# A change to a kernel

A Trainium2 kernel in Tile for eight cores. Each change is traced through the code before it is run; then its result is given, and at the end why.

## The inputs

From the reference program:

~~~python
kernel_name = 'mk_vit_tower_d1_tok_img1024_r4_0c5a11'
~~~

The reference program's inputs, by name, type and shape, before any split over the cores:

~~~text
x: bfloat16 [16, 3, 96, 96]
L0_tok_weight: bfloat16 [256, 768]
L0_tok_class_token: bfloat16 [1, 1, 256]
L0_tok_pos_embedding: bfloat16 [1, 1, 256]
L0_attn_Wqkv: bfloat16 [256, 768]
L0_attn_Wout: bfloat16 [256, 256]
L0_attn_bout: bfloat16 [256]
L0_ffn_w_q: bfloat16 [256, 512]
L0_ffn_w_k: bfloat16 [256, 512]
L0_ffn_w_gate: bfloat16 [256, 64]
L0_ffn_value_experts: bfloat16 [8, 8, 256, 64]
L0_ffn_output_experts: bfloat16 [8, 8, 64, 256]
~~~

## The kernel

This version passes the check below.

~~~python
import numpy as np
import ml_dtypes
from concourse import bass, mybir
from concourse.libnrt import PhysicalAddress, get_dma_mask_from_physical, logical_to_physical_core_id
BF = mybir.dt.bfloat16
F32 = mybir.dt.float32
ALU = mybir.AluOpType
ACT = mybir.ActivationFunctionType
AX = mybir.AxisListType
NEG = -1.0e30
MAGIC = 12582912.0
P = 37
T = 74
def input_shard_spec():
    return {"x": (("core_a", "core_b", "hbm"), None, None, None)}
def _consts():
    bf = ml_dtypes.bfloat16
    def pack(items):
        cols, parts, off = {}, [], 0
        for name, a in items:
            full = np.zeros((128, a.shape[1]), np.float32)
            full[: a.shape[0]] = a
            cols[name] = (off, a.shape[0], a.shape[1])
            off += a.shape[1]
            parts.append(full)
        return np.concatenate(parts, 1).astype(bf), cols
    perm = np.zeros((72, 72))
    for b in range(2):
        for c in range(3):
            for h in range(6):
                for s in range(2):
                    perm[b * 36 + c * 12 + h * 2 + s, (c * 2 + s) * 12 + b * 6 + h] = 1
    a_items = [("perm", perm), ("eye6", np.eye(6)), ("ident", np.eye(128))]
    i2 = np.zeros((P, 128))
    i2[:, :P] = np.eye(P)
    i2[:, 64 : 64 + P] = np.eye(P)
    k = np.arange(P)
    onesb = np.zeros((128, 128))
    onesb[:P, :P] = 1
    onesb[64 : 64 + P, 64 : 64 + P] = 1
    i2x = np.zeros((128, P))
    i2x[:P] = np.eye(P)
    i2x[64 : 64 + P] = np.eye(P)
    swp = np.zeros((128, 128))
    for r in range(128):
        swp[r ^ 1, r] = 1
    sel = np.zeros((2, 128, 128))
    for u in range(2):
        for q in range(128):
            sel[u, 2 * (q % 64) + u, q] = 1
    l2 = np.zeros((2, T))
    l2[0] = 1
    l2[1, 0] = 1
    l2[1, P] = 1
    b_items = [
        ("i2", i2),
        ("mkq", np.where(k[:, None] > k[None, :], NEG, 0.0)),
        ("mqk", np.where(k[None, :] > k[:, None], NEG, 0.0)),
        ("onesb", onesb),
        ("i2x", i2x),
        ("swp", swp),
        ("sel0", sel[0]),
        ("sel1", sel[1]),
        ("l2", l2),
        ("rev", np.tile(8.0 - np.arange(8), (128, 1))),
    ]
    ca, acols = pack(a_items)
    i = np.arange(8, dtype=np.float32)
    theta = np.power(np.float32(10000.0), np.float32(-2.0) * (i - np.float32(1.0)) / np.float32(16)).astype(np.float32)
    ang = np.arange(P, dtype=np.float32)[:, None] * theta[None, :]
    cos, sin = np.cos(ang), np.sin(ang)
    r = np.arange(128)
    pair = (r % 16) // 2
    sgn = np.where(r % 2 == 0, -1.0, 1.0)
    ct = np.tile(cos[:, pair].T, (1, 2))
    st = np.tile((sin[:, pair] * sgn[None, :]).T, (1, 2))
    cs = np.where((r % 32 < 16)[:, None], ct, st)
    cb, bcols = pack(b_items + [("ct", ct), ("st", st), ("cs", cs)])
    return ca, acols, cb, bcols
def kernel(tc, ins, outs):
    nc = tc.nc
    ca_np, acols, cb_np, bcols = _consts()
    ca_d = nc.inline_tensor(ca_np, name="ca_const")
    cb_d = nc.inline_tensor(cb_np, name="cb_const")
    x = ins["x"]
    with (
        tc.sbuf_pool(name="sb", bufs=1) as sb,
        tc.psum_pool(name="ps", bufs=1) as pp,
    ):
      with tc.manual_schedule():
        def ps(name, shape, bank, dt=F32):
            return pp.tile(shape, dt, name=name, offset=bank * 2048)
        def st(name, shape, dt=BF):
            return sb.tile(shape, dt, name=name)
        mm = nc.tensor.matmul
        V_ = nc.vector
        S_ = nc.scalar
        G_ = nc.gpsimd
        X = st("X", [72, 768])
        CA = st("CA", list(ca_np.shape))
        W = st("W", [128, 2, 768])
        Wqkv = st("Wqkv", [128, 2, 768])
        R2 = st("R2", [2, 256])
        CB = st("CB", list(cb_np.shape))
        Wo = st("Wo", [128, 5, 256])
        WoC = st("WoC", [128, 5, 256])
        Wg = st("Wg", [128, 2, 64])
        Wq = st("Wq", [128, 2, 512])
        Wk = st("Wk", [128, 2, 512])
        V = st("V", [128, 4, 8, 4, 64])
        V2 = st("V2", [128, 4, 4, 4, 128])
        O = st("O", [128, 32, 256])
        every = st("every", [T, 7, 256])
        S_.preload_act_table_set("natural_log_exp_and_others")
        dma = nc.sync.dma_start
        tw = ins["L0_tok_weight"].rearrange("(c p) n -> p c n", c=2)
        wor = ins["L0_attn_Wout"].rearrange("(c j r) n -> j r c n", j=4, r=16)
        vr = ins["L0_ffn_value_experts"].rearrange("e h (p c) k -> e p h (c k)", c=4)
        orr = ins["L0_ffn_output_experts"].rearrange("e (g h) k d -> g (h k) e d", h=2)
        Ov = O[:].rearrange("p (g e) d -> p g e d", g=4)
        pc = lambda n: ins[n].rearrange("(p c) n -> p c n", c=2)
        def load_v(e):
            dma(out=V[64 * (e % 2) : 64 * (e % 2) + 64, e // 2].rearrange("p h c k -> p h (c k)"), in_=vr[e])
        def load_wo(j):
            dma(out=Wo[32 * j : 32 * j + 16, 0:4], in_=wor[j])
        dma(out=X[:], in_=x.rearrange("b c (h s p) w -> (b c h s) (p w)", s=2, p=8))
        S_.dma_start(out=CA[:], in_=ca_d[:, :])
        dma(out=W[:, 0], in_=tw[:, 0])
        S_.dma_start(out=W[:, 1], in_=tw[:, 1])
        wz = st("wz", [128, 512])
        V_.memset(wz[:, 0:256].bitcast(F32), 0.0)
        V_.memset(wz[:, 256:512].bitcast(F32), 0.0)
        onef = st("onef", [128, 128], F32)
        G_.memset(onef[:], 1.0)
        ones = st("ones", [128, 128])
        G_.memset(ones[:], 1.0)
        oneb = st("oneb", [128, 128])
        G_.memset(oneb[:], 1.0 / 256)
        noneb = st("noneb", [128, 128])
        G_.memset(noneb[:], -1.0 / 256)
        tpb = st("tpb", [128, 2, T])
        G_.memset(tpb[:].rearrange("p c (b t) -> p c b t", b=2)[:, :, :, 0:1], 0.0)
        eps6 = st("eps6", [128, 2], F32)
        G_.memset(eps6[:, 0:1], 1e-6)
        G_.memset(eps6[:, 1:2], 1e-5)
        xTs, sqs = [], []
        for i in range(2):
            xT = st(f"xT{i}", [128, 2, 2, 64])
            G_.memset(xT[:, :, :, 36:64].bitcast(F32), 0.0)
            xTs.append(xT)
            sqs.append(st(f"sq{i}", [128, 2, 2, 64]))
        v1 = st("v1", [128, 272])
        G_.memset(v1[:, 256:272], 0.0)
        G_.memset(Wo[:].bitcast(F32), 0.0)
        dma(out=Wqkv[:], in_=pc("L0_attn_Wqkv"))
        dma(out=CB[:], in_=cb_d[:, :])
        dma(out=R2[0:1, :], in_=ins["L0_tok_pos_embedding"][0])
        dma(out=R2[1:2, :], in_=ins["L0_tok_class_token"][0])
        dma(out=Wq[:], in_=pc("L0_ffn_w_q"))
        load_wo(0)
        load_wo(1)
        dma(out=Wk[:], in_=pc("L0_ffn_w_k"))
        load_wo(2)
        load_wo(3)
        dma(out=Wo[0:1, 4], in_=ins["L0_attn_bout"].rearrange("(o n) -> o n", o=1))
        load_v(0)
        dma(out=Wg[:], in_=pc("L0_ffn_w_gate"))
        for e in range(1, 8):
            load_v(e)
        for g in range(4):
            dma(out=Ov[:, g], in_=orr[g])
        def ca(name, rows=None, hi=None):
            o, r, n = acols[name]
            return CA[0 : (rows or r), o : o + (hi or n)]
        def cb(name, rows=None):
            o, r, n = bcols[name]
            return CB[0 : (rows or r), o : o + n]
        ident = ca("ident")
        warm = ps("warm", [128, 512], 5)
        def fill(n, cols=512):
            for _ in range(n):
                mm(warm[:, 0:cols], lhsT=wz[:, 0:128], rhs=wz[:, 0:cols], start=True, stop=True)
        A = st("A", [72, 6])
        X2 = st("X2", [72, 6, 128])
        Xw = X[:].rearrange("r (p w q) -> r w p q", p=8, w=6)
        X2w = X2[:].rearrange("r w (p q) -> r w p q", p=8)
        V_.tensor_reduce(out=A[:], in_=Xw, axis=AX.XY, op=ALU.max, apply_absolute_value=True)
        S_.copy(out=X2w[:, 0:4], in_=Xw[:, 0:4])
        G_.tensor_copy(out=X2w[:, 4:6], in_=Xw[:, 4:6])
        idp = st("idp", [128, 64, 2])
        o = acols["ident"][0]
        for u in range(2):
            r = slice(64 * u, 64 * u + 64)
            G_.tensor_copy(out=idp[r], in_=CA[r, o + 64 * u : o + 64 * u + 64].unsqueeze(2).broadcast_to([64, 64, 2]))
        psA = ps("psA", [6, 72], 3, BF)
        psX = ps("psX", [128, 6, 72], 2, BF)
        psU = ps("psU", [128, 1], 6)
        psW = [ps("psW0", [128, 3, 256], 0, BF), ps("psW1", [128, 3, 256], 1, BF)]
        psB = ps("psB", [128, 2, 6, 12], 4)
        WA = st("WA", [128, 2, 768])
        U16 = mybir.dt.uint16
        def wabs(c):
            V_.tensor_scalar(out=WA[:, c].bitcast(U16), in0=W[:, c].bitcast(U16), scalar1=0x7FFF, scalar2=None, op0=ALU.bitwise_and)
        def wsum(c):
            for g in range(6):
                mm(psU[:], lhsT=WA[:, c, g * 128 : g * 128 + 128], rhs=ones[:, 0:1], start=(c == 0 and g == 0), stop=(c == 1 and g == 5))
        def wtrans(c, gs):
            for g in gs:
                ch, s = g // 2, g % 2
                src = W[:, c, s * 384 : (s + 1) * 384].rearrange("o (n t) -> o t n", t=3)[:, ch]
                nc.tensor.transpose(out=psW[g // 3][:, g % 3, c * 128 : (c + 1) * 128], in_=src, identity=ident)
        fill(6)
        fill(1, 128)
        nc.tensor.transpose(out=psA[:], in_=A[:], identity=ca("perm"))
        for w in range(6):
            nc.tensor.transpose(out=psX[:, w], in_=X2[:, w], identity=ca("perm"))
        wabs(0)
        wtrans(0, range(6))
        M = st("M", [6, 12])
        V_.tensor_reduce(out=M[:], in_=psA[:].rearrange("w (g n) -> w n g", g=6), axis=AX.X, op=ALU.max)
        XS = st("XS", [128, 6, 72])
        S_.copy(out=XS[:], in_=psX[:])
        XTs = st("XTs", [128, 6, 72])
        Ms = st("Ms", [6, 2, 12], F32)
        V_.tensor_scalar(out=Ms[:, 1], in0=M[:], scalar1=1e-8, scalar2=1.0 / 127.0, op0=ALU.max, op1=ALU.mult)
        wabs(1)
        V_.reciprocal(out=Ms[:, 0], in_=Ms[:, 1])
        D = st("D", [6, 2, 6, 12], F32)
        def dexp(u, eng):
            eng.tensor_tensor(
                out=D[:, u], in0=Ms[:, u].unsqueeze(1).broadcast_to([6, 6, 12]),
                in1=ca("eye6").unsqueeze(2).broadcast_to([6, 6, 12]), op=ALU.mult,
            )
        def bcast(u):
            mm(psB[:, u].rearrange("p w n -> p (w n)"), lhsT=onef[0:6, :], rhs=D[:, u].rearrange("r w n -> r (w n)"), start=True, stop=True)
        dexp(0, V_)
        dexp(1, G_)
        V_.tensor_tensor(out=XTs[:], in0=XS[:], in1=XS[:], op=ALU.mult)
        wsum(0)
        wsum(1)
        bcast(0)
        asum = st("asum", [128, 1], F32)
        V_.tensor_copy(out=asum[:], in_=psU[:])
        MS = ps("MS", [128, 512], 2)
        psM2 = MS[:, 0:72]
        psS = ps("psS", [128, 1], 3)[:]
        wtrans(1, range(3))
        mm(psS, lhsT=onef[:], rhs=asum[:], start=True, stop=True)
        wtrans(1, range(3, 6))
        for g in range(6):
            mm(psM2.rearrange("p (w n) -> p w n", w=6), lhsT=ones[:], rhs=XTs[:].rearrange("p w (g n) -> p g w n", g=6)[:, g], start=(g == 0), stop=(g == 5))
        r0 = st("r0", [128, 72], F32)
        th = st("th", [128, 3], F32)
        nw = 1.0 / (256 * 768)
        U32 = mybir.dt.uint32
        Y = st("Y", [128, 6, 72], F32)
        V_.tensor_tensor(
            out=Y[:].rearrange("p g (n w) -> p w g n", w=6),
            in0=XS[:].rearrange("p w (g n) -> p w g n", g=6),
            in1=psB[:, 0].unsqueeze(2).broadcast_to([128, 6, 6, 12]),
            op=ALU.mult,
        )
        V_.tensor_scalar(out=th[:, 0:1], in0=psS, scalar1=0.5 * nw, scalar2=0.5e-5, op0=ALU.mult, op1=ALU.max)
        V_.tensor_scalar(out=th[:, 1:2], in0=psS, scalar1=-0.5 * nw, scalar2=-0.5e-5, op0=ALU.mult, op1=ALU.min)
        V_.tensor_scalar(out=th[:, 2:3], in0=psS, scalar1=0.5 * nw, scalar2=0.5e-5, op0=ALU.mult, op1=ALU.max)
        V_.tensor_scalar(out=th[:, 0:2].bitcast(U32), in0=th[:, 0:2].bitcast(U32), scalar1=1, scalar2=None, op0=ALU.bitwise_or)
        V_.tensor_scalar(out=Y[:], in0=Y[:], scalar1=MAGIC, scalar2=MAGIC - 128.0, op0=ALU.add, op1=ALU.max)
        XTq = st("XTq", [128, 6, 72])
        V_.tensor_scalar(out=XTq[:], in0=Y[:], scalar1=MAGIC + 127.0, scalar2=MAGIC, op0=ALU.min, op1=ALU.subtract)
        WT = st("WT", [128, 3, 256])
        G1 = st("G1", [128, 6, 256])
        G2 = st("G2", [128, 6, 256])
        S_.copy(out=WT[:], in_=psW[0][:])
        S_.activation(out=G1[:, 3:5], in_=psW[1][:, 0:2], func=ACT.Sign, bias=th[:, 1:2])
        S_.activation(out=r0[:], in_=psM2, func=ACT.Ln, scale=1.0 / 768.0, bias=eps6[:, 0:1])
        S_.activation(out=G2[:, 3:5], in_=psW[1][:, 0:2], func=ACT.Sign, bias=th[:, 0:1])
        S_.activation(out=r0[:], in_=r0[:], func=ACT.Exp, scale=-0.5)
        fill(4)
        bcast(1)
        psC = ps("psC", [128, 2, T], 3)
        for c in range(2):
            mm(psC[:, c], lhsT=R2[:].rearrange("r (o c) -> r c o", c=2)[:, c], rhs=cb("l2"), start=True, stop=True)
        hb = st("hb", [128, 2, T])
        h1 = st("h1", [128, 2, T], F32)
        psP = ps("psP", [128, 2, 512], 6)
        def tproj(G, gs, first=False, last=False):
            for g in gs:
                for c in range(2):
                    mm(psP[:, c, 0:72], lhsT=G[:, g].rearrange("p (o c) -> p c o", c=2)[:, c], rhs=XTq[:, g],
                       start=(first and g == gs[0]), stop=(last and g == gs[-1]))
        fill(2)
        V_.tensor_scalar(out=G1[:, 0:3], in0=WT[:], scalar1=th[:, 0:1], scalar2=2.0, op0=ALU.is_gt, op1=ALU.mult)
        V_.tensor_scalar(out=G2[:, 0:3], in0=WT[:], scalar1=th[:, 1:2], scalar2=-2.0, op0=ALU.is_lt, op1=ALU.mult)
        V_.tensor_scalar(out=G1[:, 5], in0=psW[1][:, 2], scalar1=th[:, 0:1], scalar2=2.0, op0=ALU.is_gt, op1=ALU.mult)
        V_.tensor_scalar(out=G2[:, 5], in0=psW[1][:, 2], scalar1=th[:, 1:2], scalar2=-2.0, op0=ALU.is_lt, op1=ALU.mult)
        tproj(G1, (0, 1, 2), first=True)
        tproj(G1, (3, 4))
        tproj(G2, (0, 1, 2))
        tproj(G1, (5,))
        tproj(G2, (3, 4))
        tproj(G2, (5,), last=True)
        S_.copy(out=hb[:], in_=psC[:])
        dq = st("dq", [128, 72], F32)
        V_.scalar_tensor_tensor(
            out=dq[:].rearrange("p (n w) -> p w n", w=6), in0=psB[:, 1], scalar=th[:, 2:3],
            in1=r0[:].rearrange("p (w n) -> p w n", w=6), op0=ALU.mult, op1=ALU.mult,
        )
        psm0 = ps("psm0", [128, 2, 512], 0)
        for c in range(2):
            mm(psm0[:, c, 0:T], lhsT=R2[:].rearrange("r (o c) -> r c o", c=2)[:, c], rhs=cb("l2"), start=True, stop=False)
            for c2 in range(2):
                mm(psm0[:, c, 0:T], lhsT=noneb[:], rhs=hb[:, c2], start=False, stop=False)
        pv = lambda t: t[:].rearrange("p c (b t) -> p c b t", b=2)[:, :, :, 1:P]
        dqv = dq[:].rearrange("p (b t) -> p b t", b=2).unsqueeze(1).broadcast_to([128, 2, 2, 36])
        pPv = psP[:, :, 0:72].rearrange("p c (b t) -> p c b t", b=2)
        for c in range(2):
            V_.tensor_tensor(out=pv(tpb)[:, c], in0=pPv[:, c], in1=dqv[:, c], op=ALU.mult)
        V_.tensor_copy(out=h1[:], in_=psC[:])
        for c2 in range(2):
            for c in range(2):
                mm(psm0[:, c, 0:T], lhsT=noneb[:], rhs=tpb[:, c2], start=False, stop=(c2 == 1))
        WX = [st(f"WX{i}", [128, 2, 4, 4, 32]) for i in range(2)]
        def pad(dst, half, src_off, swap):
            d = dst[:].rearrange("p c m j (f r) -> p c f (m j) r", f=2)[:, :, half]
            w = Wqkv[:, :, src_off : src_off + 256].rearrange("p c (h r) -> p c h r", h=16)
            if not swap:
                G_.tensor_copy(out=d, in_=w)
            else:
                d = d.rearrange("p c h (i t) -> p c t h i", t=2)
                w = w.rearrange("p c h (i t) -> p c t h i", t=2)
                for c in range(2):
                    for t in range(2):
                        G_.tensor_copy(out=d[:, c, t], in_=w[:, c, 1 - t])
        pad(WX[1], 0, 256, False)
        pad(WX[1], 1, 256, False)
        pad(WX[0], 0, 0, False)
        pad(WX[0], 1, 0, True)
        Z = st("Z", [128, 64, 64])
        G_.tensor_copy(out=Z[:].bitcast(F32), in_=idp[:].bitcast(F32).broadcast_to([128, 64, 32]))
        gv = st("gv", [128, 32, 2, 64])
        G_.memset(gv[:].rearrange("p i b t -> p (i b) t")[:, :, 36:64].bitcast(F32), 0.0)
        def v2_copy(aa):
            for a in aa:
                for u in range(2):
                    G_.tensor_copy(
                        out=V2[:, a].bitcast(F32).rearrange("p c f (u k) -> p c f u k", u=2)[:, :, :, u],
                        in_=V[:, a].bitcast(F32).rearrange("p (c u) f k -> p c u f k", u=2)[:, :, u],
                    )
        v2_copy((0,))
        wom = st("wom", [128, 5], F32)
        junk = st("junk", [128, 256])
        for m in range(5):
            S_.activation(out=junk[:], in_=Wo[:, m], func=ACT.Copy, scale=1.0 / 256, accum_out=wom[:, m : m + 1])
        def center_wo(ms):
            for m in ms:
                V_.tensor_scalar(out=WoC[:, m], in0=Wo[:, m], scalar1=wom[:, m : m + 1], scalar2=None, op0=ALU.subtract)
        def ln_center(a, b, i):
            V_.tensor_tensor(out=xTs[i][:, :, :, 0:P], in0=a, in1=b, op=ALU.add)
            V_.tensor_tensor(out=sqs[i][:], in0=xTs[i][:], in1=xTs[i][:], op=ALU.mult)
        def ln_var(i, bank):
            sq = sqs[i]
            psv = ps(f"psvr{i}", [128, T + 1], bank)
            for c in range(2):
                mm(psv[:, 0:T].rearrange("p (b t) -> p b t", b=2), lhsT=oneb[:], rhs=sq[:, c, :, 0:P], start=(c == 0), stop=(c == 1))
            for c in range(2):
                mm(psv[:, T : T + 1], lhsT=sq[:, c].rearrange("p b t -> p (b t)"), rhs=oneb[:, 0:1], start=(c == 0), stop=(c == 1))
            return psv
        def ln_rstd(psv, i):
            rs = st(f"rs{i}", [128, T + 1], F32)
            S_.activation(out=rs[:], in_=psv[:], func=ACT.Ln, bias=eps6[:, 1:2])
            S_.activation(out=rs[:], in_=rs[:], func=ACT.Exp, scale=-0.5)
            return rs
        bt4 = lambda ap: ap.rearrange("p c (b t) -> p c b t", b=2)
        fill(1)
        ln_center(bt4(psm0[:, :, 0:T]), bt4(tpb[:]), 0)
        tp = st("tp", [128, 2, 72], F32)
        V_.tensor_tensor(out=tp[:], in0=psP[:, :, 0:72], in1=dq[:].unsqueeze(1).broadcast_to([128, 2, 72]), op=ALU.mult)
        xT = xTs[0]
        xTf = [xT[:, c].rearrange("p b t -> p (b t)") for c in range(2)]
        xTt = [xT[:, c, :, 0:P] for c in range(2)]
        fl = lambda t: t[:].rearrange("p m b t -> p m (b t)")
        psK = ps("psK", [128, 4, T], 2)
        psQ = ps("psQ", [128, 4, T], 3)
        psKs = ps("psKs", [128, 4, T], 4)
        def proj(dst, lhs, rhs):
            for m in range(4):
                for c in range(2):
                    mm(dst[:, m].rearrange("p (b t) -> p b t", b=2), lhsT=lhs(m, c), rhs=rhs[c], start=(c == 0), stop=(c == 1))
        wx = lambda W_: (lambda m, c: W_[:, c, m].rearrange("p j r -> p (j r)"))
        proj(psK, wx(WX[1]), xTt)
        psvr0 = ln_var(0, 0)
        proj(psQ, wx(WX[0]), xTt)
        qu = st("qu", [128, 4, 2, P])
        ku = st("ku", [128, 4, 2, P])
        qr = st("qr", [128, 4, 2, P])
        kr = st("kr", [128, 4, 2, P])
        m1 = st("m1", [128, 4, 2, P])
        m2 = st("m2", [128, 4, 2, P])
        r25 = st("r25", [128, 1], F32)
        tab = lambda n: cb(n).unsqueeze(1).broadcast_to([128, 4, T])
        V_.tensor_copy(out=fl(ku), in_=psK[:])
        rs = ln_rstd(psvr0, 0)
        mm(psKs[:], lhsT=cb("swp"), rhs=fl(ku), start=True, stop=True)
        V_.tensor_tensor(out=fl(m1), in0=fl(ku), in1=tab("ct"), op=ALU.mult)
        V_.tensor_tensor(out=fl(qu), in0=psQ[:], in1=rs[:, 0:T].unsqueeze(1).broadcast_to([128, 4, T]), op=ALU.mult)
        V_.tensor_scalar(out=r25[:], in0=rs[:, T : T + 1], scalar1=0.25, scalar2=None, op0=ALU.mult)
        G_.tensor_tensor(out=fl(qr), in0=fl(qu), in1=tab("cs"), op=ALU.mult)
        v2_copy((1, 2, 3))
        V_.tensor_tensor(out=fl(m2), in0=psKs[:], in1=tab("st"), op=ALU.mult)
        V_.tensor_tensor(out=kr[:], in0=m1[:], in1=m2[:], op=ALU.add)
        zer = wz[:, 0:148].rearrange("p (m n) -> p m n", m=4)
        mask = cb("mkq", rows=128).unsqueeze(1).broadcast_to([128, 4, P])
        def pair(name, bank):
            t = ps(name, [128, 2, 512], bank)
            return t, [t[:, i, 0:148].rearrange("p (m n) -> p m n", m=4) for i in range(2)]
        def init(tv, rhs):
            for v in tv:
                mm(v, lhsT=cb("i2", rows=128), rhs=rhs, start=True, stop=False, skip_group_check=True)
        def scores(tvs, q, k, K, js):
            for c in range(4):
                for j, tv in zip(js, tvs):
                    for b in range(2):
                        mm(tv[b * 64 : b * 64 + P, c], lhsT=k[32 * j : 32 * j + K, c, b], rhs=q[32 * j : 32 * j + K, c, b],
                           start=False, stop=(c == 3 and b == 1), skip_group_check=True)
        def expo(e, i, t):
            S_.activation(out=e[:, 2 * i : 2 * i + 2].rearrange("p j m n -> p j (m n)"), in_=t[:, :, 0:148], func=ACT.Exp, scale=r25[:])
        eu = st("eu", [128, 4, 4, P])
        er = st("er", [128, 4, 4, P])
        suA, suAv = pair("suA", 6)
        suB, suBv = pair("suB", 0)
        init(suAv, zer)
        init(suBv, zer)
        fill(1)
        scores(suAv + suBv, qu, ku, 16, range(4))
        expo(eu, 0, suA)
        expo(eu, 1, suB)
        fill(1)
        psV = ps("psV", [128, 256], 4)
        for c in range(2):
            mm(psV[:], lhsT=xTf[c], rhs=Wqkv[:, c, 512:768], start=(c == 0), stop=(c == 1))
        srA, srAv = pair("srA", 2)
        init(srAv, mask)
        scores(srAv, qr, kr, 32, (0, 1))
        expo(er, 0, srA)
        V_.tensor_scalar(out=v1[:, 0:256], in0=psV[:], scalar1=rs[:, T : T + 1], scalar2=None, op0=ALU.mult)
        srB, srBv = pair("srB", 6)
        init(srBv, mask)
        scores(srBv, qr, kr, 32, (2, 3))
        expo(er, 1, srB)
        center_wo(range(5))
        V_.tensor_tensor(out=pv(h1), in0=tp[:].rearrange("p c (b t) -> p c b t", b=2), in1=pv(h1), op=ALU.add)
        psD = ps("psD", [128, 2, 512], 0)
        fill(1)
        for j in range(4):
            for b in range(2):
                r = slice(b * 64, b * 64 + P)
                mm(psD[32 * j : 32 * j + 32, b, 0:148], lhsT=ones[r, 0:32], rhs=eu[r, j].rearrange("p m n -> p (m n)"), start=True, stop=True, skip_group_check=True)
        rd = st("rd", [128, 2, 148], F32)
        S_.activation(out=rd[:], in_=psD[:, :, 0:148], func=ACT.Ln)
        S_.activation(out=rd[:], in_=rd[:], func=ACT.Exp, scale=-1.0)
        psY = ps("psY", [128, 2, 512], 2)
        fill(1)
        for j2 in range(2):
            for c in range(4):
                for j in (2 * j2, 2 * j2 + 1):
                    for b in range(2):
                        r = slice(b * 64, b * 64 + P)
                        hd = 4 * c + j
                        mm(psY[32 * j : 32 * j + 32, b, c * P : c * P + P], lhsT=v1[r, 16 * hd : 16 * hd + 32], rhs=er[r, j, c], start=True, stop=True, skip_group_check=True)
        yT = st("yT", [128, 4, 2, P])
        V_.tensor_tensor(
            out=yT[:].rearrange("p c b t -> p b c t"), in0=psY[:, :, 0:148].rearrange("p b (c t) -> p b c t", c=4),
            in1=rd[:].rearrange("p b (c t) -> p b c t", c=4), op=ALU.mult,
        )
        psO = ps("psO", [128, 2, 512], 6)
        psOr = ps("psOr", [128, 2, T], 5)
        def outproj(dst, W_):
            for c in range(2):
                lhs = lambda m: W_[:, m].rearrange("p (o c) -> p c o", c=2)[:, c]
                mm(dst[:, c, 0:T], lhsT=lhs(4), rhs=ones[:, 0:T], start=True, stop=False)
                for m in range(4):
                    mm(dst[:, c, 0:T], lhsT=lhs(m), rhs=yT[:, m].rearrange("p b t -> p (b t)"), start=False, stop=(m == 3))
        fill(3)
        outproj(psO, WoC)
        outproj(psOr, Wo)
        orr_sb = st("orr_sb", [128, 2, T], F32)
        h2 = st("h2", [128, 2, T], F32)
        ln_center(bt4(psO[:, :, 0:T]), xTs[0][:, :, :, 0:P], 1)
        x2 = xTs[1]
        x2f = [x2[:, c].rearrange("p b t -> p (b t)") for c in range(2)]
        x2t = [x2[:, c, :, 0:P] for c in range(2)]
        psG = ps("psG", [128, 8, 8], 4)
        psq = ps("psq", [128, 4, T], 2)
        psk = ps("psk", [128, 4, T], 3)
        psx = ps("psx", [128, 4, T], 0)
        for c in range(2):
            mm(psG[:], lhsT=x2f[c], rhs=Wg[:, c], start=(c == 0), stop=(c == 1))
        for f in range(4):
            mm(psx[:, f].rearrange("p (b t) -> p b t", b=2), lhsT=cb(f"sel{f // 2}"), rhs=x2t[f % 2], start=True, stop=True)
        psvr1 = ln_var(1, 1)
        proj(psq, lambda m, c: Wq[:, c, m * 128 : (m + 1) * 128], x2t)
        proj(psk, lambda m, c: Wk[:, c, m * 128 : (m + 1) * 128], x2t)
        x4 = st("x4", [128, 4, T])
        rs2 = st("rs2", [128, T + 1], F32)
        S_.copy(out=x4[:], in_=psx[:])
        S_.activation(out=rs2[:], in_=psvr1[:], func=ACT.Ln, bias=eps6[:, 1:2])
        S_.activation(out=rs2[:], in_=rs2[:], func=ACT.Exp, scale=-0.5)
        ml = st("ml", [128, 8], F32)
        eq = st("eq", [128, 8, 8], F32)
        key = st("key", [128, 8, 8], F32)
        m8 = st("m8", [128, 8], F32)
        ge = st("ge", [128, 8], F32)
        gm = st("gm", [128, 4, 8, 2])
        q2 = st("q2", [128, 4, 2, P])
        k2 = st("k2", [128, 4, 2, P])
        rb = rs2[:, 0:T].unsqueeze(1).broadcast_to([128, 4, T])
        V_.tensor_reduce(out=ml[:], in_=psG[:], axis=AX.X, op=ALU.max, negate=True)
        V_.tensor_tensor(out=eq[:], in0=psG[:], in1=ml[:].unsqueeze(2).broadcast_to([128, 8, 8]), op=ALU.add)
        V_.scalar_tensor_tensor(out=key[:], in0=eq[:], scalar=0.0, in1=cb("rev").unsqueeze(1).broadcast_to([128, 8, 8]), op0=ALU.is_ge, op1=ALU.mult)
        V_.tensor_reduce(out=m8[:], in_=key[:], axis=AX.X, op=ALU.max)
        V_.tensor_tensor(out=eq[:], in0=key[:], in1=m8[:].unsqueeze(2).broadcast_to([128, 8, 8]), op=ALU.is_equal)
        S_.activation(out=ge[:], in_=ml[:], func=ACT.Exp, scale=rs2[:, T : T + 1])
        V_.tensor_tensor(out=fl(q2)[:, 0:2], in0=psq[:, 0:2], in1=rb[:, 0:2], op=ALU.mult)
        V_.tensor_scalar(out=ge[:], in0=ge[:], scalar1=1.0, scalar2=None, op0=ALU.add)
        V_.reciprocal(out=ge[:], in_=ge[:])
        V_.tensor_tensor(out=gm[:].rearrange("p c e t -> p c t e"), in0=eq[:].rearrange("p (c t) e -> p c t e", t=2), in1=ge[:].rearrange("p (c t) -> p c t", t=2).unsqueeze(3).broadcast_to([128, 4, 2, 8]), op=ALU.mult)
        V_.tensor_tensor(out=fl(q2)[:, 2:4], in0=psq[:, 2:4], in1=rb[:, 2:4], op=ALU.mult)
        V_.tensor_tensor(out=fl(k2), in0=psk[:], in1=rb, op=ALU.mult)
        exp_of = lambda i: i // 8 * 8 + 2 * (i % 4) + i // 4 % 2
        gB = st("gB", [128, 32, T])
        vals = st("vals", [128, 4, 128])
        oT = st("oT", [128, 4, 2, P])
        GO = st("GO", [128, 32, T])
        ea = st("ea", [128, 2, 4, P])
        rd2 = st("rd2", [128, 2, 148], F32)
        gT = st("gT", [128, T])
        nm = st("nm", [128, 2, 4])
        DD = st("DD", [128, 2, 4, P])
        bt = lambda ap: ap.rearrange("p i (b t) -> p i b t", b=2)
        def values(c, t, aa):
            for a in aa:
                for f in range(4):
                    for rho in range(2):
                        mm(t[:, 4 * rho + a, 0:T], lhsT=V2[64 * rho : 64 * rho + 64, a, c, f],
                           rhs=x4[64 * rho : 64 * rho + 64, f], start=(f == 0), stop=(f == 3), skip_group_check=True)
        def pad_fill(t, n):
            for k in range(n):
                o = 4 * (k % 2)
                mm(t[:, o : o + 4, T:128], lhsT=wz[:, 0:128], rhs=wz[:, 0:216].rearrange("p (i t) -> p i t", i=4), start=True, stop=True, skip_group_check=True)
        def gates(c, rhos):
            ts = {rho: ps(f"psgb{c}{rho}", [128, 4, 128], 4 + rho) for rho in rhos}
            for i in range(4):
                for rho in rhos:
                    e = exp_of(c * 8 + rho * 4 + i)
                    r = slice(64 * rho, 64 * rho + 64)
                    mm(ts[rho][:, i, 0:T], lhsT=Z[r, 2 * e : 2 * e + 2].rearrange("r a k -> r (a k)"), rhs=gT[r], start=True, stop=True, skip_group_check=True)
            for rho in rhos:
                i0 = c * 8 + rho * 4
                S_.copy(out=gB[:, i0 : i0 + 4], in_=ts[rho][:, :, 0:T])
        def gated(c, t):
            for rho in range(2):
                i0 = c * 8 + rho * 4
                V_.tensor_tensor(out=gv[:, i0 : i0 + 4, :, 0:P], in0=bt(t[:, 4 * rho : 4 * rho + 4, 0:T]), in1=bt(gB[:, i0 : i0 + 4]), op=ALU.mult)
        def gsum(c):
            i0 = c * 8
            V_.tensor_tensor(out=gv[:, i0 : i0 + 4, :, 0:P], in0=gv[:, i0 : i0 + 4, :, 0:P], in1=gv[:, i0 + 4 : i0 + 8, :, 0:P], op=ALU.add)
        def esum(c, bank, n):
            psE = ps(f"psE{c}", [128, 128], bank)
            for i in range(n):
                mm(psE[:], lhsT=gv[:, 8 * c + i].rearrange("p b t -> p (b t)"), rhs=ident, start=(i == 0), stop=(i == n - 1))
            def evac(on_dve=False):
                if on_dve:
                    V_.tensor_scalar(out=vals[:, c], in0=psE[:], scalar1=rs2[:, T : T + 1], scalar2=None, op0=ALU.mult)
                else:
                    S_.activation(out=vals[:, c], in_=psE[:], func=ACT.Copy, scale=rs2[:, T : T + 1])
            return evac
        pso = {}
        def attend(c):
            pso[c] = ps(f"pso{c}", [128, 2, 512], {1: 2, 2: 0, 0: 2, 3: 0}[c])
            for p in range(2):
                for b in range(2):
                    r = slice(b * 64, b * 64 + P)
                    mm(pso[c][64 * p : 64 * p + 64, b, 0:P], lhsT=vals[r, c, 64 * p : 64 * p + 64], rhs=ea[r, p, c], start=True, stop=True, skip_group_check=True)
        def combine(c):
            V_.tensor_tensor(out=oT[:, c], in0=pso[c][:, :, 0:P], in1=rd2[:, :, c * P : c * P + P], op=ALU.mult)
        def spread(c, i0, i1, eng):
            eng.tensor_tensor(out=GO[:, c * 8 + i0 : c * 8 + i1], in0=gB[:, c * 8 + i0 : c * 8 + i1], in1=oT[:, c].rearrange("p b t -> p (b t)").unsqueeze(1).broadcast_to([128, i1 - i0, T]), op=ALU.mult)
        def project(c):
            for u in range(2):
                for i in range(8 * c, 8 * c + 8):
                    mm(psF[:, u], lhsT=O[:, exp_of(i)].rearrange("p (d c) -> p c d", c=2)[:, u], rhs=GO[:, i], start=(c == 1 and i == 8), stop=(c == 3 and i == 31))
        vp = lambda c, bank: ps(f"psvt{c}", [128, 8, 128], bank)
        t0 = vp(0, 6)
        values(0, t0, range(4))
        vt0 = st("vt0", [128, 8, T])
        S_.copy(out=vt0[:], in_=t0[:, :, 0:T])
        S_.copy(out=orr_sb[:], in_=psOr[:])
        G_.tensor_tensor(out=h2[:], in0=orr_sb[:], in1=h1[:], op=ALU.add)
        t1 = vp(1, 0)
        values(1, t1, range(4))
        psGT = ps("psGT", [128, 2, 64], 4)
        for u in range(2):
            mm(psGT[64 * u : 64 * u + 64].rearrange("p b t -> p (b t)"), lhsT=gm[:].rearrange("p c e t -> p (c e t)"), rhs=ident, start=True, stop=True, skip_group_check=True)
        S_.copy(out=gT[:].rearrange("p (b t) -> p b t", b=2), in_=psGT[:, :, 0:P])
        ss = ps("ss", [128, 2, 512], 2)
        sv = lambda p, o: ss[:, p, o : o + 148].rearrange("p (m n) -> p m n", m=4)
        def sinit(o, m):
            for p in range(2):
                mm(sv(p, o), lhsT=cb("i2", rows=128), rhs=cb(m, rows=128).unsqueeze(1).broadcast_to([128, 4, P]), start=True, stop=False, skip_group_check=True)
        def sdot(o, lhs, rhs):
            for c in range(4):
                for p in range(2):
                    for b in range(2):
                        mm(sv(p, o)[b * 64 : b * 64 + P, c], lhsT=lhs[64 * p : 64 * p + 64, c, b], rhs=rhs[64 * p : 64 * p + 64, c, b],
                           start=False, stop=(o == 0 and c == 3 and b == 1), skip_group_check=True)
        t2 = vp(2, 6)
        values(2, t2, (0, 1))
        gates(1, (0,))
        gates(1, (1,))
        sinit(0, "mqk")
        sdot(0, q2, k2)
        values(2, t2, (2, 3))
        V_.tensor_reduce(out=nm[:], in_=ss[:, :, 0:148].rearrange("p f (m n) -> p f m n", m=4), axis=AX.X, op=ALU.max, negate=True)
        G_.tensor_tensor(
            out=DD[:].rearrange("p f c n -> p (f c) n"), in0=cb("i2x").unsqueeze(1).broadcast_to([128, 8, P]),
            in1=nm[:].rearrange("p f c -> p (f c)").unsqueeze(2).broadcast_to([128, 8, P]), op=ALU.mult,
        )
        G_.memset(every[:].bitcast(F32), 0.0)
        gates(2, (0,))
        gates(2, (1,))
        sinit(148, "mkq")
        sdot(148, k2, q2)
        gated(1, t1)
        gates(0, (0,))
        gates(0, (1,))
        gated(2, t2)
        for p in range(2):
            mm(sv(p, 148), lhsT=cb("onesb"), rhs=DD[:, p], start=False, stop=True, skip_group_check=True)
        S_.activation(out=ea[:].rearrange("p f m n -> p f (m n)"), in_=ss[:, :, 148:296], func=ACT.Exp, scale=0.125)
        t3 = vp(3, 0)
        values(3, t3, (0, 1))
        gates(3, (0,))
        gates(3, (1,))
        values(3, t3, (2, 3))
        gated(0, vt0)
        gsum(0)
        psd = ps("psd", [128, 2, 512], 2)
        for p in range(2):
            for b in range(2):
                r = slice(b * 64, b * 64 + P)
                mm(psd[64 * p : 64 * p + 64, b, 0:148], lhsT=ones[r, 0:64], rhs=ea[r, p].rearrange("p m n -> p (m n)"), start=True, stop=True, skip_group_check=True)
        e1 = esum(1, 6, 8)
        e2 = esum(2, 7, 8)
        S_.activation(out=rd2[:], in_=psd[:, :, 0:148], func=ACT.Ln)
        e1()
        S_.activation(out=rd2[:], in_=rd2[:], func=ACT.Exp, scale=-1.0)
        e2()
        gated(3, t3)
        gsum(3)
        attend(1)
        esum(0, 6, 4)()
        attend(2)
        esum(3, 7, 4)()
        combine(1)
        spread(1, 0, 8, V_)
        combine(2)
        psFt = ps("psF", [128, 2, 512], 4)
        psF = psFt[:, :, 0:T]
        attend(0)
        project(1)
        attend(3)
        spread(2, 0, 8, V_)
        combine(0)
        project(2)
        spread(0, 0, 8, V_)
        combine(3)
        project(0)
        spread(3, 0, 8, V_)
        project(3)
        resT = st("resT", [128, 2, T])
        V_.tensor_tensor(out=resT[:], in0=psF, in1=h2[:], op=ALU.add)
        psR = ps("psR", [T, 2, 128], 6, BF)
        for u in range(2):
            nc.tensor.transpose(out=psR[:, u], in_=resT[:, u], identity=ident)
        res = st("res", [T, 256])
        S_.copy(out=res[:].rearrange("t (d c) -> t c d", c=2), in_=psR[:])
      ov = outs[0].rearrange("(r b) t d -> (b t) r d", b=2)
      nc.sync.dma_start(out=ov[:, 0], in_=res[:])
      def route(arm, rank):
          node = arm.node_id_4
          base = arm.logical - arm.logical % 8
          src, dst = (
              PhysicalAddress.from_phys(logical_to_physical_core_id(base + r, node), node_id=node) for r in (rank, 0)
          )
          return dst, get_dma_mask_from_physical(src.phys, dst.phys)
      with tc.collective(replica_groups=[list(range(8))], shared_outs=[every[:]], sems=1) as cc:
          (recv,) = cc.sems
          for arm in tc.SwitchCoreId([mybir.EngineType.Pool], n=256):
              rank = arm.logical % 8
              if rank == 0:
                  total = sum(bin(route(arm, r)[1]).count("1") for r in range(1, 8))
                  cc.wait_entry_barrier(synchronizes=[every[:]])
                  cc.wait_inc(recv, total, acquire=[every[:]])
              else:
                  root, mask = route(arm, rank)
                  cc.remote_dma(
                      every[:, rank - 1], res[:], remote_sem=recv, pid=root.pnc, routing_id=root.rid, dma_engine_mask=mask
                  )
      nc.sync.dma_start(out=ov[:, 1:5], in_=every[:, 0:4])
      S_.dma_start(out=ov[:, 5:8], in_=every[:, 4:7])
~~~

## The check

Each version is built for the chip and then run in the instruction-level simulator with its race detector on. The run must end, and the outputs must be finite and agree with the reference within bounds. A version can fail by a data race, a semaphore race, a deadlock, NaN or inf, wrong values, a read of memory that it has not written, or a refusal by the build. The simulator fills memory that was never written with NaN and refuses most reads of bytes that still belong to an earlier tile. Tile gives a tile its slot at its first write; tiles of one tag take their slots in the order in which the code first writes them, while other ready work may be reordered; a deadlock over slots is found when the kernel is built.

## Change 1, to the kernel above

~~~diff
--- before.py
+++ after.py
@@ -187,15 +187,10 @@
         V_.tensor_reduce(out=A[:], in_=Xw, axis=AX.XY, op=ALU.max, apply_absolute_value=True)
         S_.copy(out=X2w[:, 0:4], in_=Xw[:, 0:4])
         G_.tensor_copy(out=X2w[:, 4:6], in_=Xw[:, 4:6])
-        idp = st("idp", [128, 64, 2])
-        o = acols["ident"][0]
-        for u in range(2):
-            r = slice(64 * u, 64 * u + 64)
-            G_.tensor_copy(out=idp[r], in_=CA[r, o + 64 * u : o + 64 * u + 64].unsqueeze(2).broadcast_to([64, 64, 2]))
         psA = ps("psA", [6, 72], 3, BF)
         psX = ps("psX", [128, 6, 72], 2, BF)
         psU = ps("psU", [128, 1], 6)
-        psW = [ps("psW0", [128, 3, 256], 0, BF), ps("psW1", [128, 3, 256], 1, BF)]
+        psW = [ps("psW0", [128, 6, 128], 0, BF), ps("psW1", [128, 6, 128], 1, BF)]
         psB = ps("psB", [128, 2, 6, 12], 4)
         WA = st("WA", [128, 2, 768])
         U16 = mybir.dt.uint16
@@ -208,7 +203,7 @@
             for g in gs:
                 ch, s = g // 2, g % 2
                 src = W[:, c, s * 384 : (s + 1) * 384].rearrange("o (n t) -> o t n", t=3)[:, ch]
-                nc.tensor.transpose(out=psW[g // 3][:, g % 3, c * 128 : (c + 1) * 128], in_=src, identity=ident)
+                nc.tensor.transpose(out=psW[c][:, g], in_=src, identity=ident)
         fill(6)
         fill(1, 128)
         nc.tensor.transpose(out=psA[:], in_=A[:], identity=ca("perm"))
@@ -221,6 +216,9 @@
         XS = st("XS", [128, 6, 72])
         S_.copy(out=XS[:], in_=psX[:])
         XTs = st("XTs", [128, 6, 72])
+        S_.activation(out=XTs[:], in_=XS[:], func=ACT.Square)
+        WT = st("WT", [128, 6, 256])
+        S_.copy(out=WT[:, :, 0:128], in_=psW[0][:])
         Ms = st("Ms", [6, 2, 12], F32)
         V_.tensor_scalar(out=Ms[:, 1], in0=M[:], scalar1=1e-8, scalar2=1.0 / 127.0, op0=ALU.max, op1=ALU.mult)
         wabs(1)
@@ -235,7 +233,6 @@
             mm(psB[:, u].rearrange("p w n -> p (w n)"), lhsT=onef[0:6, :], rhs=D[:, u].rearrange("r w n -> r (w n)"), start=True, stop=True)
         dexp(0, V_)
         dexp(1, G_)
-        V_.tensor_tensor(out=XTs[:], in0=XS[:], in1=XS[:], op=ALU.mult)
         wsum(0)
         wsum(1)
         bcast(0)
@@ -267,13 +264,12 @@
         V_.tensor_scalar(out=Y[:], in0=Y[:], scalar1=MAGIC, scalar2=MAGIC - 128.0, op0=ALU.add, op1=ALU.max)
         XTq = st("XTq", [128, 6, 72])
         V_.tensor_scalar(out=XTq[:], in0=Y[:], scalar1=MAGIC + 127.0, scalar2=MAGIC, op0=ALU.min, op1=ALU.subtract)
-        WT = st("WT", [128, 3, 256])
         G1 = st("G1", [128, 6, 256])
         G2 = st("G2", [128, 6, 256])
-        S_.copy(out=WT[:], in_=psW[0][:])
-        S_.activation(out=G1[:, 3:5], in_=psW[1][:, 0:2], func=ACT.Sign, bias=th[:, 1:2])
+        S_.copy(out=WT[:, :, 128:256], in_=psW[1][:])
         S_.activation(out=r0[:], in_=psM2, func=ACT.Ln, scale=1.0 / 768.0, bias=eps6[:, 0:1])
-        S_.activation(out=G2[:, 3:5], in_=psW[1][:, 0:2], func=ACT.Sign, bias=th[:, 0:1])
+        S_.activation(out=G1[:, 5], in_=WT[:, 5], func=ACT.Sign, bias=th[:, 1:2])
+        S_.activation(out=G2[:, 5], in_=WT[:, 5], func=ACT.Sign, bias=th[:, 0:1])
         S_.activation(out=r0[:], in_=r0[:], func=ACT.Exp, scale=-0.5)
         fill(4)
         bcast(1)
@@ -289,16 +285,28 @@
                     mm(psP[:, c, 0:72], lhsT=G[:, g].rearrange("p (o c) -> p c o", c=2)[:, c], rhs=XTq[:, g],
                        start=(first and g == gs[0]), stop=(last and g == gs[-1]))
         fill(2)
-        V_.tensor_scalar(out=G1[:, 0:3], in0=WT[:], scalar1=th[:, 0:1], scalar2=2.0, op0=ALU.is_gt, op1=ALU.mult)
-        V_.tensor_scalar(out=G2[:, 0:3], in0=WT[:], scalar1=th[:, 1:2], scalar2=-2.0, op0=ALU.is_lt, op1=ALU.mult)
-        V_.tensor_scalar(out=G1[:, 5], in0=psW[1][:, 2], scalar1=th[:, 0:1], scalar2=2.0, op0=ALU.is_gt, op1=ALU.mult)
-        V_.tensor_scalar(out=G2[:, 5], in0=psW[1][:, 2], scalar1=th[:, 1:2], scalar2=-2.0, op0=ALU.is_lt, op1=ALU.mult)
-        tproj(G1, (0, 1, 2), first=True)
-        tproj(G1, (3, 4))
+        WX = [st(f"WX{i}", [128, 2, 4, 4, 32]) for i in range(2)]
+        def pad(dst, half, src_off, swap):
+            d = dst[:].rearrange("p c m j (f r) -> p c f (m j) r", f=2)[:, :, half]
+            w = Wqkv[:, :, src_off : src_off + 256].rearrange("p c (h r) -> p c h r", h=16)
+            if not swap:
+                G_.tensor_copy(out=d, in_=w)
+            else:
+                d = d.rearrange("p c h (i t) -> p c t h i", t=2)
+                w = w.rearrange("p c h (i t) -> p c t h i", t=2)
+                for c in range(2):
+                    for t in range(2):
+                        G_.tensor_copy(out=d[:, c, t], in_=w[:, c, 1 - t])
+        pad(WX[1], 0, 256, False)
+        pad(WX[1], 1, 256, False)
+        G_.tensor_scalar(out=G2[:, 0:3], in0=WT[:, 0:3], scalar1=th[:, 1:2], scalar2=-2.0, op0=ALU.is_lt, op1=ALU.mult)
+        V_.tensor_scalar(out=G1[:, 0:5], in0=WT[:, 0:5], scalar1=th[:, 0:1], scalar2=2.0, op0=ALU.is_gt, op1=ALU.mult)
+        V_.tensor_scalar(out=G2[:, 3:5], in0=WT[:, 3:5], scalar1=th[:, 1:2], scalar2=-2.0, op0=ALU.is_lt, op1=ALU.mult)
+        tproj(G1, (0, 1, 2, 3, 4), first=True)
+        tproj(G1, (5,))
         tproj(G2, (0, 1, 2))
-        tproj(G1, (5,))
-        tproj(G2, (3, 4))
-        tproj(G2, (5,), last=True)
+        tproj(G2, (5,))
+        tproj(G2, (3, 4), last=True)
         S_.copy(out=hb[:], in_=psC[:])
         dq = st("dq", [128, 72], F32)
         V_.scalar_tensor_tensor(
@@ -319,24 +327,8 @@
         for c2 in range(2):
             for c in range(2):
                 mm(psm0[:, c, 0:T], lhsT=noneb[:], rhs=tpb[:, c2], start=False, stop=(c2 == 1))
-        WX = [st(f"WX{i}", [128, 2, 4, 4, 32]) for i in range(2)]
-        def pad(dst, half, src_off, swap):
-            d = dst[:].rearrange("p c m j (f r) -> p c f (m j) r", f=2)[:, :, half]
-            w = Wqkv[:, :, src_off : src_off + 256].rearrange("p c (h r) -> p c h r", h=16)
-            if not swap:
-                G_.tensor_copy(out=d, in_=w)
-            else:
-                d = d.rearrange("p c h (i t) -> p c t h i", t=2)
-                w = w.rearrange("p c h (i t) -> p c t h i", t=2)
-                for c in range(2):
-                    for t in range(2):
-                        G_.tensor_copy(out=d[:, c, t], in_=w[:, c, 1 - t])
-        pad(WX[1], 0, 256, False)
-        pad(WX[1], 1, 256, False)
         pad(WX[0], 0, 0, False)
         pad(WX[0], 1, 0, True)
-        Z = st("Z", [128, 64, 64])
-        G_.tensor_copy(out=Z[:].bitcast(F32), in_=idp[:].bitcast(F32).broadcast_to([128, 64, 32]))
         gv = st("gv", [128, 32, 2, 64])
         G_.memset(gv[:].rearrange("p i b t -> p (i b) t")[:, :, 36:64].bitcast(F32), 0.0)
         def v2_copy(aa):
@@ -543,6 +535,7 @@
                     for rho in range(2):
                         mm(t[:, 4 * rho + a, 0:T], lhsT=V2[64 * rho : 64 * rho + 64, a, c, f],
                            rhs=x4[64 * rho : 64 * rho + 64, f], start=(f == 0), stop=(f == 3), skip_group_check=True)
+        oi = acols["ident"][0]
         def pad_fill(t, n):
             for k in range(n):
                 o = 4 * (k % 2)
@@ -553,7 +546,7 @@
                 for rho in rhos:
                     e = exp_of(c * 8 + rho * 4 + i)
                     r = slice(64 * rho, 64 * rho + 64)
-                    mm(ts[rho][:, i, 0:T], lhsT=Z[r, 2 * e : 2 * e + 2].rearrange("r a k -> r (a k)"), rhs=gT[r], start=True, stop=True, skip_group_check=True)
+                    mm(ts[rho][:, i, 0:T], lhsT=CA[r, oi + 64 * rho + 2 * e : oi + 64 * rho + 2 * e + 2].unsqueeze(2).broadcast_to([64, 2, 64]), rhs=gT[r], start=True, stop=True, skip_group_check=True)
             for rho in rhos:
                 i0 = c * 8 + rho * 4
                 S_.copy(out=gB[:, i0 : i0 + 4], in_=ts[rho][:, :, 0:T])
~~~

### Trace

1. The hunks, in order.
 - Hunk 1 removes `idp`, the kernel-level `o` and `r`, and two Pool copies. It reshapes `psW` to two [128, 6, 128] bf16 tiles in banks 0 and 1.
 - Hunk 2 makes `wtrans` write `psW[c][:, g]`.
 - Hunk 3 adds an ACT `Square` into `XTs`, creates `WT` as [128, 6, 256] and adds an ACT copy of its first half.
 - Hunk 4 removes the DVE square.
 - Hunk 5 removes the old `WT` and its copy, adds the second-half copy, and moves the two `Sign` calls to group 5, reading `WT`.
 - Hunk 6 moves `WX`, `pad` and the two `WX[1]` pairs up, re-divides the G1/G2 work over Pool, DVE and ACT, and reorders `tproj`.
 - Hunk 7 removes the old place of `pad`, and `Z` with its copy.
 - Hunks 8 and 9 add `oi` and feed `gates` from `CA` with a broadcast stationary operand.

2. Removed names. `idp` was read only by the `Z` copy, and `Z` only in `gates`; both reads are gone. Is the kernel-level `o` still needed? `ca`, `cb` and `pad_fill` assign their own, and `sv`, `sinit` and `sdot` take it as a parameter. `r` is assigned in every later loop that uses it. `oi` is assigned before the first call of `gates`. No unbound name remains.

3. Size of `psW`. One tile is 6 * 128 * 2 = 1536 bytes per partition, inside a 2048-byte bank. `psW[c][:, g]` is [128, 128] bf16 at byte offset 256 * g. The Trainium skill's PSUM page says that a 2-byte transpose writes pairs as 4-byte words and lands right with unit step, even run length and a 4-byte start. All hold: the run is 128 and the start a multiple of 256. It also says such a transpose clears the bank's bits and overwrites; nothing accumulates in banks 0 and 1 at that time, so no sum is lost.

4. Does `WT` hold the same numbers? Before, column c*128+o of group g sat at `psW[g // 3][:, g % 3, c * 128 + o]`. Now `WT[:, :, 0:128]` takes `psW[0]` (c=0) and `WT[:, :, 128:256]` takes `psW[1]` (c=1), so `WT[:, g, c*128+o]` is the same element. For g=0, 3 and 5 the index agrees. Both copies have [128, 6, 128] on each side.

5. Are the PSUM reads ordered? PE order is psA, psX, `wtrans(0)`, `wsum(0)`, `wsum(1)`, `bcast(0)`, `wtrans(1, 0..2)`, psS, `wtrans(1, 3..5)`, psM2. The ACT copy of `psW[0]` reads bank 0 only, while `wtrans(1)` writes bank 1, so these two no longer meet in one bank. The copy of `psW[1]` depends on all six transposes of c=1. Later `psm0` covers banks 0 and 1; its writers overlap both tiles, whose only readers are the two copies, and Tile puts the waits there. In the old code DVE and ACT read `psW[1]`; now ACT alone does.

6. `XTs`. ACT writes `Square` of `XS`, after the ACT copy that wrote `XS`; the first reader is the psM2 matmul chain. The output is bf16 as before, from fp32 arithmetic, so the sum differs by at most rounding. The Trainium skill puts square in the 1-ULP class. Whether it is in the preloaded set is not printed, but a pass places a load where a set lacks a function, so that costs time only. `bias` is left at its default, as the `Exp` call on `r0` does with success in the same engine.

7. Can the in-order queues form a cycle?
 - ACT: XS copy (psX), Square, WT half 0 (`wtrans(0)`), WT half 1 (`wtrans(1)`), Ln (psM2), two Signs (`th`), Exp.
 - DVE: A, `wabs(0)`, M (psA), Ms, `wabs(1)`, dexp(0), `asum` (psU), Y (XS, psB), `th` (psS), XTq, then G1 and G2.
 - PE's psA needs A, `wsum` needs wabs, psS needs `asum`, psM2 needs Square and the psX reader.
 
 Square precedes the wait for `wtrans(0)`, and `wtrans(0)` needs only W and CA. PE reaches `wtrans(1)` after `bcast(0)`, which needs `D[:, 0]` from DVE, which needs M. DVE's `th` needs psS, earlier in PE than anything waiting on ACT's Signs. No cycle.

8. Pool. Its order is now dexp(1), `pad(WX[1], 0..)`, `pad(WX[1], 1..)`, G2[:, 0:3], `pad(WX[0], ..)`. The pads need `Wqkv`, whose DMA sits on the sync queue ahead of every `load_wo` that needs the Pool memset of `Wo`. That memset also precedes the pads on Pool. So `Wqkv` arrives without anything later from Pool. `G2[:, 0:3]` then needs WT (ACT) and `th` (DVE), both of which finish without Pool: `bcast(1)`, the reader of dexp(1), comes after. No wait turns back.

9. Is the Pool `tensor_scalar` legal? Its operands are `WT`, `th` and `G2`, all in SBUF, and Pool is barred from PSUM only. `th[:, 1:2]` is a [128, 1] fp32 scalar. The Trainium skill does not list the ALU comparisons of Pool, so a small doubt about `is_lt` there stays. Each Q7 core reads partitions written by other engines under semaphores, and its own Pool neighbours touch other tiles, so the warning about consecutive Pool instructions does not bite.

10. Coverage and arithmetic of G1 and G2.
 - G1: DVE writes 0..4 with `is_gt` times 2; ACT writes 5 with Sign(w - t).
 - G2: Pool writes 0..2 and DVE 3..4 with `is_lt` times -2; ACT writes 5 with Sign(w + t).
 
 For w > t the comparison pair gives 2+0 and the Sign pair 1+1; between, 0+0 and -1+1; below, 0-2 and -1-1. Group 5 uses Sign in both G1 and G2, groups 0..4 comparisons in both, so no group mixes forms. The OR with 1 on `th[:, 0:2]` still keeps a bf16 weight from equalling the threshold.

11. `tproj`. The first call starts at g=0 for c=0 (bank 6) and c=1 (bank 7); `start` is true once per bank. The middle calls add G1 5, G2 0..2 and G2 5. The last has gs=(3, 4), and `stop` holds at g=4 for both c. The trips are 5+1+3+1+2 = 12 groups, each once. `psU` in bank 6 was read into `asum` earlier.

12. `gates`. Old: `Z[64u+k, j, :]` equals ident[64u+k, 64u+j] in 64 copies. New: `CA[r, oi + 64*rho + 2*e : ... + 2]` broadcast to [64, 2, 64].
 - First (c=1, rho=0, i=0): index 8, e=8, columns oi+16..17, rows 0..63.
 - Middle (c=2, rho=1, i=1): index 21, e = 16+2+1 = 19, columns oi+102..103, rows 64..127; ones at rows 102 and 103, which are 64+38 and 64+39.
 - Last (c=3, rho=1, i=3): index 31, e = 24+6+1 = 31, columns oi+126..127, the last of ident.
 
 The values are the same, `CA` is written only by its DMA, and it is bf16 like `gT`.

13. Is a three-dimensional stationary operand with step 0 legal? It has 64 partitions from 0 or 64 and 2*64 = 128 columns, in bf16. The partition step is one row, as the SBUF page demands; later dims are free element steps along the partition, and an operand is encoded with up to four dims. The fast weight load range of column steps, -1023 to 1024, includes 0, though the inner repeat is broken by a jump of one element between halves. Nothing there forbids it, but every other `lhsT` in the code is two-dimensional, so a builder check on its rank cannot be excluded from the printed lines. Output and `rhs` shapes, [128, 74] and [64, 74], are unchanged, and the two row tiles keep separate banks 4 and 5.

14. Space. `Z` (8192 bytes per partition) and `idp` (256) go, and `WT` grows by 1536; SBUF use falls.

15. Weighing. No ordering fault, uncovered slice or wrong index turned up. The riskiest new access is the broadcast `lhsT=CA[r, oi + 64 * rho + 2 * e : ...]`; its bounds and values close in step 12, and only an unseen build rule could refuse it, with the Pool `is_lt` a lesser doubt of the same kind. The forecast is that the version passes.

Verdict before the run: it passes the check (chance of passing: 86 in 100).

### Result

The version was refused by the build.

~~~text
AssertionError: matmul: the stationary operand (lhsT) lowers to [[206, 64], [1, 2], [0, 64]], which must be a [K, M] pattern with exactly one free dimension (got 3 dims including the partition dim); slice or rearrange lhsT so its free dims merge (the compiler back end: "RHS AP can only have one free dimension")
~~~

## Trying a fix

Step 13 came to this operand and left a builder rule open: `CA[r, ...].unsqueeze(2).broadcast_to([64, 2, 64])` in `gates` lowers to [206, 64], [1, 2], [0, 64], where 206 = 72 + 6 + 128. Steps 1 and 0 cannot merge into one free dimension. One column per matmul leaves only [0, 64].

~~~diff
--- before.py
+++ after.py
@@ -547,5 +547,7 @@
                     e = exp_of(c * 8 + rho * 4 + i)
                     r = slice(64 * rho, 64 * rho + 64)
-                    mm(ts[rho][:, i, 0:T], lhsT=CA[r, oi + 64 * rho + 2 * e : oi + 64 * rho + 2 * e + 2].unsqueeze(2).broadcast_to([64, 2, 64]), rhs=gT[r], start=True, stop=True, skip_group_check=True)
+                    for a in range(2):
+                        col = oi + 64 * rho + 2 * e + a
+                        mm(ts[rho][64 * a : 64 * a + 64, i, 0:T], lhsT=CA[r, col : col + 1].broadcast_to([64, 64]), rhs=gT[r], start=True, stop=True, skip_group_check=True)
             for rho in rhos:
                 i0 = c * 8 + rho * 4
~~~

Each matmul now has a stationary operand of 64 rows and one free dimension of step 0; halves a=0 and a=1 fill output partitions 0..63 and 64..127 with the rows that `Z` gave. The count rises from 32 to 64, each a complete sum. Column tiles may share a bank, and the row tiles keep banks 4 and 5. The remaining risks are a rule against step 0 and the Pool `is_lt`; both look smaller than the cured fault. Chance of passing: 80 in 100.

The patched version passed the check.

The run confirms that the build accepts a single free dimension of step 0 in `lhsT`, and that the Pool `is_lt` passes the check; the patched version was not run on a chip. The patch cures the fault and adds no wait. `Z` and `idp` stay removed, as the change intended. It gives up the one 128-column matmul per gate row: `gates` now issues 64 matmuls instead of 32. No other printed `lhsT` needs mending.

## Why change 1 failed

The rule that decides comes from the message: the stationary operand must have exactly one free dimension. Two free dims merge only if the outer step equals the inner step times the inner count, here 0 * 64 = 0, and it is 1. The removed `Z` protected these lines: its copies lay contiguous, so `.rearrange("r a k -> r (a k)")` gave one run of 128. The build gave no program, so nothing reaches a chip.

The trace in hindsight. Step 13 went wrong. It reached the exact operand and asked whether it is legal, then answered "Nothing there forbids it", resting on an operand encoding of up to four dims and on the fast weight load range. Those describe operands in general and a range of steps; the build sets a narrower limit for the stationary one.

The step noted that the repeat is "broken by a jump of one element between halves", but drew from the two-dimensional form of every other `lhsT` only a doubt about a check on rank. Step 15 named that doubt and weighed it too lightly. The printed code pointed to it: `gates` flattened with `"r a k -> r (a k)"`, and `wx`, `esum` and the transpose of `gm` also merge their free dims, while `rhs` operands such as `x2t` keep two.

Step 8 says that `WT` and `th` finish without Pool. That is too wide: `th` comes from `psS`, which needs Pool's memsets of `ones` and `onef`. Those come before `G2[:, 0:3]` on Pool, so the step's conclusion that no wait turns back still holds.

Step 12's index arithmetic holds, and the patched version relies on it column by column. Step 0 was not the obstacle, since the patched version keeps it. The lesser doubt of steps 9 and 15, `is_lt` on Pool, is unfounded as far as the check goes: the patched version keeps that line.

To carry over. When a change replaces a materialised stationary operand with a broadcast view, write out its [step, count] pairs and check that the free dims of `lhsT` merge into one. A step-0 inner dim under a step-1 outer dim does not merge.
